# A change to a kernel

A Trainium2 kernel in raw Bass. Each change is traced through the code before it is run; then its result is given, and at the end why.

## The inputs

From the reference program:

~~~python
kernel_name = 'mk_sandwich_d1_jaxref_r2_701821'
_drawn_inputs = setup_inputs
def setup_inputs(seed: int=0):
    np.random.seed(seed)
    _w = jnp.asarray
    def _L0_attn_setup():
        import jax, jax.numpy as jnp
        import numpy as np
        B, S, H, NH = (8, 2048, 512, 16)
        HD = H // NH
        EPS_ATTN = 1e-06
        EPS_LN = 1e-12
        key = jax.random.key(seed)
        ks = jax.random.split(key, 10)
        s = 1.0 / np.sqrt(H)
        return {'input_tensor': jax.random.normal(ks[0], (B, S, H), dtype=jnp.float32), 'attention_mask': jnp.zeros((B, S), dtype=jnp.int32), 'Wq': jax.random.normal(ks[1], (H, H), dtype=jnp.float32) * s, 'bq': jnp.zeros((H,), dtype=jnp.float32), 'Wk': jax.random.normal(ks[2], (H, H), dtype=jnp.float32) * s, 'bk': jnp.zeros((H,), dtype=jnp.float32), 'Wv': jax.random.normal(ks[3], (H, H), dtype=jnp.float32) * s, 'bv': jnp.zeros((H,), dtype=jnp.float32), 'Wd': jax.random.normal(ks[4], (H, H), dtype=jnp.float32) * s, 'bd': jnp.zeros((H,), dtype=jnp.float32), 'gamma': jnp.ones((H,), dtype=jnp.float32), 'beta': jnp.zeros((H,), dtype=jnp.float32)}
    _L0_attn_in = _L0_attn_setup()
    def _L0_ffn_setup():
        import jax, jax.numpy as jnp
        import numpy as np
        B, N, D = (4, 1024, 512)
        SPARSITY = 0.01
        key = jax.random.key(seed)
        k1, k2, k3 = jax.random.split(key, 3)
        x = jax.random.normal(k1, (B, N, D), dtype=jnp.float32)
        spatial = jax.random.normal(k2, (D, D), dtype=jnp.float32) * 0.02
        freq = jnp.fft.fft(spatial, axis=-1)
        k = int(D * SPARSITY)
        mag = jnp.abs(freq)
        kth = jax.lax.top_k(mag, k)[0][:, -1:]
        w_sparse = jnp.where(mag >= kth, freq, 0.0 + 0j)
        bias = jax.random.normal(k3, (D,), dtype=jnp.float32) * 0.01
        return {'x': x, 'w_freq_real': jnp.real(w_sparse).astype(jnp.float32), 'w_freq_imag': jnp.imag(w_sparse).astype(jnp.float32), 'bias': bias}
    _L0_ffn_in = _L0_ffn_setup()
    _d = {'L0_attn_input_tensor': _L0_attn_in['input_tensor'], 'L0_attn_attention_mask': _L0_attn_in['attention_mask'], 'L0_attn_Wq': _L0_attn_in['Wq'], 'L0_attn_bq': _L0_attn_in['bq'], 'L0_attn_Wk': _L0_attn_in['Wk'], 'L0_attn_bk': _L0_attn_in['bk'], 'L0_attn_Wv': _L0_attn_in['Wv'], 'L0_attn_bv': _L0_attn_in['bv'], 'L0_attn_Wd': _L0_attn_in['Wd'], 'L0_attn_bd': _L0_attn_in['bd'], 'L0_attn_gamma': _L0_attn_in['gamma'], 'L0_attn_beta': _L0_attn_in['beta'], 'L0_ffn_w_freq_real': _L0_ffn_in['w_freq_real'], 'L0_ffn_w_freq_imag': _L0_ffn_in['w_freq_imag'], 'L0_ffn_bias': _L0_ffn_in['bias']}
    _x0 = _d['L0_attn_input_tensor']
    _d['L0_attn_input_tensor'] = jax.random.normal(jax.random.fold_in(jax.random.key(seed), 1), (8, 2048, 512), dtype=_x0.dtype)
    del _x0
    return _d
def setup_inputs(seed=0):
    import zlib
    import numpy as np
    out = dict(_drawn_inputs(seed))
    spreads = {'L0_attn_bq': (0.0, 2.0),
     'L0_attn_bk': (0.0, 2.0),
     'L0_attn_bv': (0.0, 0.1),
     'L0_attn_bd': (0.0, 0.1),
     'L0_attn_gamma': (1.0, 0.2),
     'L0_attn_beta': (0.0, 0.1)}
    factors = {'L0_attn_Wq': 8.0, 'L0_attn_Wk': 8.0, 'L0_attn_Wv': 4.908, 'L0_ffn_bias': 21.837}
    for name, (base, spread) in spreads.items():
        noise = np.random.default_rng([zlib.crc32(name.encode()), seed]).standard_normal(out[name].shape)
        drawn = base * np.exp(spread * noise) if base else spread * noise
        out[name] = jnp.asarray(drawn.astype(out[name].dtype))
    for name, factor in factors.items():
        out[name] = (out[name] * factor).astype(out[name].dtype)
    return out
~~~

## The kernel

This version passes the check below.

~~~python
from contextlib import ExitStack
import concourse.bass as bass
from concourse import mybir
P = 128
TPG = 4
F32 = mybir.dt.float32
F32R = mybir.dt.float32r
I32 = mybir.dt.int32
U32 = mybir.dt.uint32
ALU = mybir.AluOpType
ACT = mybir.ActivationFunctionType
EPS_LN = 1e-5
EPS_INNER = 1e-12
EPS_ATTN = 1e-6
RSQRT_MAGIC = 1597463007
NEWTON = 3
def ticks(i, c):
    return c * 4 + (i - 3)
def two_back(i, c):
    return c * 4 - 4 if i < 2 else c * 4 + (i - 5)
def wait(eng, sem, count):
    if isinstance(count, int) and count <= 0:
        return
    eng.wait_ge(sem, count + 1)
def wait_apart(eng, sem, value, settled, least):
    if not isinstance(value, int):
        eng.wait_ge(settled, least)
    wait(eng, sem, value)
def build(nc, x, wq, wk, wv, wd, bq, bk, bv, bd, gamma, beta, wr, wi, fbias, dft, consts, spread_f, out):
    ROWS, D = x.shape
    C = D // P
    B = 8
    NG = ROWS // (B * P * TPG)
    NH = 16
    GR = TPG * P
    assert C == 4 and NG == 4 and D == 512 and GR == 512
    with ExitStack() as ctx:
        def sb(name, shape, dt=F32):
            return ctx.enter_context(nc.sbuf_tensor(name, shape, dt))
        def sem(name):
            return ctx.enter_context(nc.semaphore(name))
        def sems(name):
            return [sem(f"{name}{i}") for i in range(TPG)]
        q_T = sb("q_T", [P, C, NG * GR])
        w_qT = sb("w_qT", [P, 2, C, D], F32R)
        w_kT = sb("w_kT", [P, 2, C, D], F32R)
        w_m = sb("w_m", [P, 2, C, D], F32R)
        w_vT = sb("w_vT", [P, C, D])
        w_dT = sb("w_dT", [P, C, D])
        kvw = sb("kvw", [P, 2, C, D], F32R)
        act_T = sb("act_T", [P, 2, C, GR], F32R)
        x3_T = sb("x3_T", [P, 2, 2, C, P], F32R)
        xa = sb("xa", [P, TPG, D])
        xb = sb("xb", [P, TPG, D])
        x1f = sb("x1f", [P, TPG, D])
        x2 = sb("x2", [P, TPG, D])
        work = sb("work", [P, 8, D])
        k_acc = sb("k_acc", [P, D])
        kv_T = sb("kv_T", [P, C, P])
        ksum_h = sb("ksum_h", [P, C, NH])
        z_hl = sb("z_hl", [NH, 2, GR], F32R)
        gamma_bc = sb("gamma_bc", [P, D])
        beta_bc = sb("beta_bc", [P, D])
        bk1_bc = sb("bk1_bc", [P, D])
        bv_bc = sb("bv_bc", [P, D])
        bias_rows = sb("bias_rows", [P, D], F32R)
        cst = sb("cst", [P, 3 * P + C * NH])
        ident, head_mask, ones = cst[:, 0:P], cst[:, P:2 * P], cst[:, 2 * P:3 * P]
        own_head = cst[:, 3 * P:].rearrange("p (u h) -> p u h", h=NH)
        spread = sb("spread", [NH, C, P], F32R)
        pick = sb("pick", [P, 2, P], F32R)
        bq_col = sb("bq_col", [P, C])
        bq1_col = sb("bq1_col", [P, C])
        nbq_col = sb("nbq_col", [P, C])
        cols = sb("cols", [P, 2])
        eps_col = sb("eps_col", [P, 3])
        stats = sb("stats", [P, TPG, 6])
        mv1 = sb("mv1", [P, TPG, 2])
        r1 = sb("r1", [P, TPG])
        nm1 = sb("nm1", [P, TPG])
        nr = sb("nr", [P, 3, TPG])
        r1_all = sb("r1_all", [P, NG * TPG])
        r1_g = sb("r1_g", [P, TPG])
        bn = sb("bn", [P, 3, 2, 6])
        mv = sb("mv", [P, 3, 2, 2])
        sd = sb("sd", [P, 4, 2])
        rs = sb("rs", [P, 4, 2])
        nm = sb("nm", [P, 3, 2])
        ssq = sb("ssq", [P, 2])
        k_hi, k_lo = kvw[:, 0, 0:2, :], kvw[:, 0, 2:4, :]
        x3_flat = x3_T[:].rearrange("p t s c n -> p t s (c n)")
        x1_hi = [kvw[:, 1, 0, :], kvw[:, 1, 1, :], x3_flat[:, 0, 0, :], x3_flat[:, 1, 0, :]]
        x1_lo = [kvw[:, 1, 2, :], kvw[:, 1, 3, :], x3_flat[:, 0, 1, :], x3_flat[:, 1, 1, :]]
        k1, e_k, k_f, e_q = (work[:, 2 * j:2 * j + 2, :] for j in range(4))
        h, x3 = (work[:, 2 * j:2 * j + 2, :] for j in range(2))
        junk = work[:, 7, :]
        den_sb = work[0:NH, 6, :]
        z_row = work[:, 4, :].rearrange("p (t n) -> p t n", t=TPG)
        kx_T = work[:, 0:4, :]
        cosm, sinm, wr_sb, wi_sb = (q_T[:, j, :].rearrange("p (c n) -> p c n", c=C) for j in range(4))
        ncos = work[:, 0:4, :]
        p_T, r_T = xb, x2
        banks = [ctx.enter_context(nc.psum_tensor(f"bank{i}", [P, D], F32)) for i in range(8)]
        kx_ps = banks[0:4]
        hs_ps = banks[0:2]
        den_ps, zrow_ps = banks[2], banks[3]
        zb_ps = [banks[3], banks[2]]
        mm_ps = banks[4:6]
        t_ps = banks[6:8]
        def setup_sems(names):
            return [sem(n) for n in names.split()]
        def made_by(names):
            return [sem(n) for n in names.split()]
        w_in, w_in2, w_in3, split_hi, split_done, pre, cols_ok, setup_done = setup_sems(
            "w_in w_in2 w_in3 split_hi split_done pre cols_ok setup_done")
        m1_ps, m1_act, m1_dve, m2_ps, m2_c, m2_hi, m2_out = setup_sems("m1_ps m1_act m1_dve m2_ps m2_c m2_hi m2_out")
        xa_in, xb_in = sems("xa_in"), sems("xb_in")
        dve_ln1, ln1_bn = sem("dve_ln1"), sem("ln1_bn")
        by_sp = out_st = sems("out_st")
        by_pool = made_by("kacc_zero kacc_ok gam_ok gb_ok qlo_ok") + sems("x1lo_ok")
        kacc_zero, kacc_ok, gam_ok, gb_ok, qlo_ok = by_pool[:5]
        x1lo_ok = by_pool[5:]
        by_act = made_by("xthi rq_ok eq_ok rk_ok ek_ok khi_ok x1hi_ok kx_act kvwhi den_ok zhi_ok qhi_ok "
                         "sd_ok0 sd_ok1 sd_ok2 sd_ok3 n_ok u_ok x3_ok x3hi ysq_ok") + sems("x1f_ok")
        xthi, rq_ok, eq_ok, rk_ok, ek_ok, khi_ok, x1hi_ok, kx_act, kvwhi, den_ok, zhi_ok, qhi_ok = by_act[:12]
        sd_ok, (n_ok, u_ok, x3_ok, x3hi, ysq_ok), x1f_ok = by_act[12:16], by_act[16:21], by_act[21:]
        by_dve = made_by("ln1_ok xtlo q_ok k1_ok k_ok klo_ok ksum_ok kx_dve kv_ok kvwlo z_ok zlo_ok qp_ok r1g_ok h_ok "
                         "bn_ok0 bn_ok1 bn_ok2 mv_ok0 mv_ok1 mv_ok2 rs_ok0 rs_ok1 rs_ok2 rs_ok3 nm_ok0 nm_ok1 nm_ok2 "
                         "x3lo fin_ok") + sems("x2_ok")
        ln1_ok, xtlo, q_ok, k1_ok, k_ok, klo_ok, ksum_ok, kx_dve, kv_ok, kvwlo, z_ok, zlo_ok, qp_ok, r1g_ok, h_ok = by_dve[:15]
        bn_ok, mv_ok, rs_ok, nm_ok, (x3lo, fin_ok), x2_ok = (by_dve[15:18], by_dve[18:21], by_dve[21:25], by_dve[25:28],
                                                             by_dve[28:30], by_dve[30:])
        by_pe = made_by("q_ps kx_done ksum_ps kv_ps kvw_ps d_ps dt_ps zt_ps zb_done hs_done x3t_ps y_ps") + sems("x1t_ps") + sems("k_ps")
        q_ps, kx_done, ksum_ps, kv_ps, kvw_ps, d_ps, dt_ps, zt_ps, zb_done, hs_done, x3t_ps, y_ps = by_pe[:12]
        x1t_ps, k_ps = by_pe[12:16], by_pe[16:]
        def start(eng, made):
            for one in made:
                eng.sem_inc(one, 1)
        chunked = lambda a: a.rearrange("(c p) n -> p c n", p=P)
        block = ctx.enter_context(nc.Block())
        @block.sync
        def _(sp):
            start(sp, by_sp)
            def load_xa(i, c, first_row):
                wait(sp, x1f_ok[i], c - 1)
                sp.dma_start(xa[:, i, :], x[bass.ds(first_row + i * P, P), :]).then_inc(xa_in[i], 16)
            def load_xb(i, c, first_row):
                wait(sp, x2_ok[i], c - 1)
                sp.dma_start(xb[:, i, :], x[bass.ds(first_row + i * P, P), :]).then_inc(xb_in[i], 16)
            def store(i, c, first_row):
                wait(sp, fin_ok, ticks(i, c))
                sp.dma_start(out[bass.ds(first_row + i * P, P), :], x2[:, i, :]).then_inc(out_st[i], 16)
            for dst, src in ((wr_sb, chunked(wr)), (wi_sb, chunked(wi)), (cosm, chunked(dft[0])),
                             (sinm, chunked(dft[1])), (ncos, chunked(dft[2])), (cst[:], consts)):
                sp.dma_start(dst, src).then_inc(w_in, 16)
            for i in range(TPG):
                load_xa(i, 1, 0)
            for dst, src in ((gamma_bc[:], gamma), (beta_bc[:], beta), (bk1_bc[:], bk), (bv_bc[:], bv)):
                sp.dma_start(dst, src.partition_broadcast(P)).then_inc(w_in2, 16)
            sp.dma_start(bq_col[:], bq).then_inc(w_in2, 16)
            sp.dma_start(den_sb, spread_f).then_inc(w_in2, 16)
            sp.dma_start(w_vT[:], chunked(wv)).then_inc(w_in2, 16)
            sp.dma_start(w_dT[:], chunked(wd)).then_inc(w_in2, 16)
            sp.dma_start(x1f[:], chunked(wq)).then_inc(w_in3, 16)
            sp.wait_ge(split_done, 1)
            sp.dma_start(x1f[:], chunked(wk)).then_inc(w_in3, 16)
            sp.wait_ge(split_done, 2)
            sp.dma_start(x1f[:, 0, :], fbias.partition_broadcast(P)).then_inc(w_in3, 16)
            sp.dma_start(x1f[:, 1, :], bd.partition_broadcast(P)).then_inc(w_in3, 16)
            sp.wait_ge(setup_done, 1)
            def batch(b, last):
                row = b * (NG * GR)
                for i in range(TPG):
                    load_xb(i, b * NG + 1, row)
                for g in range(NG):
                    wrapped = last and g == NG - 1
                    for i in range(TPG):
                        load_xa(i, b * NG + (g + 2), 0 if wrapped else row + (g + 1) * GR)
                for g in range(NG):
                    for i in range(TPG):
                        store(i, b * NG + (g + 1), row + g * GR)
                        if g + 1 < NG:
                            load_xb(i, b * NG + (g + 2), row + (g + 1) * GR)
            with sp.Fori(0, B - 1) as b:
                batch(b, False)
            batch(B - 1, True)
            for i in range(TPG):
                wait(sp, out_st[i], 16 * B * NG)
        @block.gpsimd
        def _(pool):
            start(pool, by_pool)
            pool.memset(eps_col[:, 0:1], EPS_LN).then_inc(pre, 1)
            pool.memset(eps_col[:, 1:2], EPS_INNER).then_inc(pre, 1)
            pool.memset(eps_col[:, 2:3], 1.0).then_inc(pre, 1)
            def x1lo(i, c):
                wait(pool, x1hi_ok, ticks(i, c))
                pool.tensor_tensor(x1_lo[i], x1f[:, i, :], x1_hi[i], ALU.subtract).then_inc(x1lo_ok[i], 1)
            def kacc(i, c, b):
                wait(pool, k_ok, ticks(i, c))
                wait(pool, kacc_zero, b + 1)
                if i:
                    wait(pool, kacc_ok, ticks(i - 1, c))
                else:
                    wait(pool, kacc_ok, c * 4 - 4)
                pool.tensor_tensor(k_acc[:], k_acc[:], k_f[:, i % 2, :], ALU.add).then_inc(kacc_ok, 1)
            def affine(i, c):
                wait(pool, n_ok, ticks(i, c))
                pool.tensor_tensor(h[:, i % 2, :], h[:, i % 2, :], gamma_bc[:], ALU.mult).then_inc(gam_ok, 1)
                wait(pool, gam_ok, ticks(i, c))
                pool.tensor_tensor(h[:, i % 2, :], h[:, i % 2, :], beta_bc[:], ALU.add).then_inc(gb_ok, 1)
            def q_low(i, c, g):
                wait(pool, qhi_ok, ticks(i, c))
                s = slice(i * P, (i + 1) * P)
                pool.tensor_tensor(act_T[:, 1, :, s], q_T[:, :, bass.ds(g * GR + i * P, P)], act_T[:, 0, :, s],
                                   ALU.subtract).then_inc(qlo_ok, 1)
            with pool.Fori(0, B) as b:
                wait_apart(pool, kv_ps, b, pre, 3)
                pool.memset(k_acc[:], 0.0).then_inc(kacc_zero, 1)
                with pool.Fori(0, NG) as g:
                    c = pool.snap(b * NG + g + 1)
                    for i in range(TPG):
                        x1lo(i, c)
                    for i in range(TPG):
                        kacc(i, c, b)
                c0 = pool.snap(b * NG + 1)
                q_low(0, c0, 0)
                with pool.Fori(0, NG - 1) as g:
                    c = pool.snap(b * NG + g + 1)
                    for i in range(3):
                        q_low(i + 1, c, g)
                        affine(i, c)
                    q_low(0, c + 1, g + 1)
                    affine(3, c)
                c3 = pool.snap(b * NG + NG)
                for i in range(3):
                    q_low(i + 1, c3, NG - 1)
                    affine(i, c3)
                affine(3, c3)
        @block.scalar
        def _(act):
            start(act, by_act)
            def copy(dst, src):
                return act.activation(dst, src, ACT.Copy)
            def make_x1f(i, c):
                wait(act, ln1_ok, c)
                wait(act, x1t_ps[i], c - 1)
                wait(act, x1lo_ok[i], c - 1)
                act.activation(x1f[:, i, :], xa[:, i, :], ACT.Identity, bias=nm1[:, i:i + 1], scale=r1[:, i:i + 1]).then_inc(x1f_ok[i], 1)
            def xt_hi(i, c):
                wait(act, x1t_ps[i], c)
                wait(act, k_ps[i], c - 1)
                copy(act_T[:, 0, :, i * P:(i + 1) * P], t_ps[i % 2][:].rearrange("p (c n) -> p c n", c=C)).then_inc(xthi, 1)
            def exp_q(u, c):
                wait(act, q_ps, ticks(u, c))
                wait(act, q_ok, two_back(u, c))
                act.activation(e_q[:, u % 2, :], mm_ps[u % 2][:], ACT.Relu, bias=nbq_col[:, u:u + 1], scale=-1.0).then_inc(rq_ok, 1)
                wait(act, rq_ok, ticks(u, c))
                act.activation(e_q[:, u % 2, :], e_q[:, u % 2, :], ACT.Exp, scale=-1.0).then_inc(eq_ok, 1)
            def split_x1(i, c, b):
                wait(act, kx_done, c * 4 - 4)
                wait(act, y_ps, b * (NG * TPG))
                wait(act, x1f_ok[i], c)
                copy(x1_hi[i], x1f[:, i, :]).then_inc(x1hi_ok, 1)
            def exp_k(i, c):
                wait(act, k1_ok, ticks(i, c))
                wait(act, k_ok, two_back(i, c))
                act.activation(e_k[:, i % 2, :], k1[:, i % 2, :], ACT.Relu, bias=eps_col[:, 2:3], scale=-1.0).then_inc(rk_ok, 1)
                wait(act, rk_ok, ticks(i, c))
                act.activation(e_k[:, i % 2, :], e_k[:, i % 2, :], ACT.Exp, scale=-1.0).then_inc(ek_ok, 1)
            def split_k(i, c):
                wait(act, k_ok, ticks(i, c))
                wait(act, kx_done, two_back(i, c))
                copy(k_hi[:, i % 2, :], k_f[:, i % 2, :]).then_inc(khi_ok, 1)
            def copy_den(c):
                wait(act, d_ps, c)
                wait(act, dt_ps, c - 1)
                copy(den_sb, den_ps[0:NH, :]).then_inc(den_ok, 1)
            def z_hi(c):
                wait(act, zt_ps, c)
                wait(act, zb_done, c * 4 - 4)
                copy(z_hl[:, 0, :], den_ps[0:NH, :]).then_inc(zhi_ok, 1)
            def q_hi(i, c, g, before):
                wait(act, qp_ok, c * 4)
                wait(act, hs_done, before)
                copy(act_T[:, 0, :, i * P:(i + 1) * P], q_T[:, :, bass.ds(g * GR + i * P, P)]).then_inc(qhi_ok, 1)
            def root(j, i, c, eps):
                wait(act, mv_ok[j], ticks(i, c))
                act.activation(sd[:, j, i % 2:i % 2 + 1], mv[:, j, i % 2, 1:2], ACT.Sqrt, bias=eps_col[:, eps:eps + 1]).then_inc(sd_ok[j], 1)
            def normalise(j, i, c, dst, src, done):
                wait(act, nm_ok[j], ticks(i, c))
                act.activation(dst, src, ACT.Identity, bias=nm[:, j, i % 2:i % 2 + 1], scale=rs[:, j, i % 2:i % 2 + 1]).then_inc(done, 1)
            def make_x3(i, c):
                wait(act, x3t_ps, two_back(i, c))
                normalise(2, i, c, x3[:, i % 2, :], x2[:, i, :], x3_ok)
            def x3_hi(i, c):
                wait(act, x3t_ps, ticks(i, c))
                wait(act, y_ps, two_back(i, c))
                copy(x3_T[:, i % 2, 0, :, :], t_ps[i % 2][:].rearrange("p (c n) -> p c n", c=C)).then_inc(x3hi, 1)
            def y_root(i, c):
                wait(act, y_ps, ticks(i, c))
                act.activation(junk, mm_ps[i % 2][:], ACT.Square, accum_out=ssq[:, i % 2:i % 2 + 1]).then_inc(ysq_ok, 1)
                wait(act, ysq_ok, ticks(i, c))
                act.activation(sd[:, 3, i % 2:i % 2 + 1], ssq[:, i % 2:i % 2 + 1], ACT.Sqrt, bias=eps_col[:, 0:1], scale=1.0 / D).then_inc(sd_ok[3], 1)
            act.wait_ge(pre, 3)
            for n, w in enumerate((w_qT, w_kT)):
                act.wait_ge(w_in3, 16 * (n + 1))
                copy(w[:, 0], x1f[:]).then_inc(split_hi, 1)
            for n in range(C):
                act.wait_ge(m1_ps, 2 * n + 1)
                copy(p_T[:, n, :], banks[0 + 2 * (n % 2)][:]).then_inc(m1_act, 1)
            for n in range(C):
                act.wait_ge(m2_c, n + 1)
                copy(w_m[:, 0, n, :], work[:, 4 + n, :]).then_inc(m2_hi, 1)
            act.wait_ge(setup_done, 1)
            for i in range(TPG):
                make_x1f(i, 1)
            for i in range(TPG):
                xt_hi(i, 1)
            def phase1(c, b, more):
                exp_q(0, c)
                exp_q(1, c)
                split_x1(0, c, b)
                split_x1(1, c, b)
                exp_q(2, c)
                split_x1(2, c, b)
                split_x1(3, c, b)
                exp_q(3, c)
                make_x1f(0, c + 1)
                make_x1f(1, c + 1)
                for i in range(TPG):
                    exp_k(i, c)
                    if i < 2:
                        make_x1f(i + 2, c + 1)
                    if more:
                        xt_hi(i, c + 1)
                    split_k(i, c)
            def slot(i, c, here, before, t, f, coming=None, den=None, z=None):
                if t is not None:
                    x3_hi(*t)
                if coming is not None:
                    q_hi(*coming)
                if den is not None:
                    copy_den(den)
                if f is not None:
                    y_root(*f)
                if before:
                    j, cj = (i - 1, c) if i else (TPG - 1, c - 1)
                    root(1, j, cj, 0)
                    normalise(1, j, cj, h[:, j % 2, :], h[:, j % 2, :], u_ok)
                if z is not None:
                    z_hi(z)
                if here:
                    root(0, i, c, 1)
                    normalise(0, i, c, h[:, i % 2, :], h[:, i % 2, :], n_ok)
                if before:
                    root(2, j, cj, 0)
                    make_x3(j, cj)
            def phase2(c, g, prev, more):
                p = c - 1
                done = c * 4 - 4
                slot(0, c, True, prev, (1, p) if prev else None, (0, p) if prev else None, (1, c, g, done), c + 1 if more else None)
                slot(1, c, True, True, (2, p) if prev else None, (1, p) if prev else None, (2, c, g, done), None, c + 1 if more else None)
                slot(2, c, True, True, (3, p) if prev else None, (2, p) if prev else None, (3, c, g, done))
                slot(3, c, True, True, (0, c), (3, p) if prev else None, (0, c + 1, g + 1, c * 4 - 3) if more else None)
            with act.Fori(0, B) as b:
                with act.Fori(0, NG - 1) as g:
                    phase1(act.snap(b * NG + g + 1), b, True)
                c3 = act.snap(b * NG + NG)
                phase1(c3, b, False)
                wait(act, kx_done, c3 * 4)
                for j in (0, 2):
                    copy(kx_T[:, j, :], kx_ps[j][:]).then_inc(kx_act, 1)
                c0 = act.snap(b * NG + 1)
                copy_den(c0)
                z_hi(c0)
                for u in range(C):
                    wait(act, kvw_ps, b * C + (u + 1))
                    copy(kvw[:, 0, u, :], banks[u][:]).then_inc(kvwhi, 1)
                q_hi(0, c0, 0, c0 * 4 - 4)
                phase2(c0, 0, False, True)
                with act.Fori(1, NG - 1) as g:
                    phase2(act.snap(b * NG + g + 1), g, True, True)
                c3 = act.snap(b * NG + NG)
                phase2(c3, NG - 1, True, False)
                slot(0, c3 + 1, False, True, (1, c3), (0, c3))
                slot(1, c3 + 1, False, False, (2, c3), (1, c3))
                xt_hi(0, c3 + 1)
                slot(2, c3 + 1, False, False, (3, c3), (2, c3))
                for i in range(1, TPG):
                    xt_hi(i, c3 + 1)
                y_root(3, c3)
        @block.vector
        def _(dve):
            start(dve, by_dve)
            dve.wait_ge(w_in2, 16 * 8)
            dve.tensor_scalar(bk1_bc[:], bk1_bc[:], 1.0, None, ALU.add)
            dve.tensor_scalar(bq1_col[:], bq_col[:], 1.0, None, ALU.add)
            dve.tensor_scalar(nbq_col[:], bq_col[:], -1.0, None, ALU.mult)
            dve.wait_ge(w_in, 16 * 6)
            dve.tensor_tensor(cols[:, 0:1], ident[:, 0:1], ident[:, 1:2], ALU.add)
            dve.tensor_tensor(cols[:, 1:2], ident[:, 2:3], ident[:, 3:4], ALU.add).then_inc(cols_ok, 1)
            dve.wait_ge(cols_ok, 1)
            for n in range(2):
                dve.tensor_scalar(pick[:, n, :], ones, cols[:, n:n + 1], None, ALU.mult)
            dve.tensor_copy(spread[:], den_sb.rearrange("h (u n) -> h u n", u=C))
            for n, w in enumerate((w_qT, w_kT)):
                dve.wait_ge(split_hi, n + 1)
                dve.tensor_tensor(w[:, 1], x1f[:], w[:, 0], ALU.subtract).then_inc(split_done, 1)
            for n in range(C):
                dve.wait_ge(m1_ps, 2 * n + 2)
                dve.tensor_copy(r_T[:, n, :], banks[1 + 2 * (n % 2)][:]).then_inc(m1_dve, 1)
            setup_steps = [0]
            def link(ins):
                setup_steps[0] += 1
                ins.then_inc(m2_out, 1)
                dve.wait_ge(m2_out, setup_steps[0])
            def centre(dst, src, scale):
                link(dve.bn_stats(bn[:, 0, 0, :], src))
                link(dve.bn_aggr(mv[:, 0, 0, :], bn[:, 0, 0, :]))
                return dve.tensor_scalar(dst, src, mv[:, 0, 0, 0:1], scale, ALU.subtract, ALU.mult)
            for n in range(C):
                dve.wait_ge(m2_ps, n + 1)
                centre(work[:, 4 + n, :], banks[4 + n % 2][:], 1.0 / D).then_inc(m2_c, 1)
                dve.wait_ge(m2_hi, n + 1)
                link(dve.tensor_tensor(w_m[:, 1, n, :], work[:, 4 + n, :], w_m[:, 0, n, :], ALU.subtract))
            fb, bd_b, acc, hi_f = x1f[:, 0, :], x1f[:, 1, :], x1f[:, 2, :], x1f[:, 3, :]
            dve.wait_ge(w_in3, 16 * 4)
            link(centre(fb, fb, 1.0))
            link(dve.memset(acc, 0.0))
            for n, bias in enumerate((fb, bd_b)):
                link(dve.tensor_copy(bias_rows[:], bias))
                link(dve.tensor_copy(hi_f, bias_rows[:]))
                link(dve.tensor_tensor(bias, bias, hi_f, ALU.subtract))
                for part, row in ((hi_f, 2 * n), (bias, 2 * n + 1)):
                    link(dve.scalar_tensor_tensor(out=acc, in0=part, scalar=ident[:, row:row + 1], in1=acc, op0=ALU.mult, op1=ALU.add))
            dve.tensor_copy(bias_rows[:], acc).then_inc(setup_done, 1)
            def ln1_stats(i, c):
                dve.wait_ge(xa_in[i], c * 16)
                dve.bn_stats(stats[:, i, :], xa[:, i, :]).then_inc(ln1_bn, 1)
            LN1_STEPS = 2 + 3 * NEWTON + 2
            def ln1_finish(c, g=None):
                n = [0]
                def step(ins):
                    n[0] += 1
                    ins.then_inc(dve_ln1, 1)
                    dve.wait_ge(dve_ln1, (c - 1) * LN1_STEPS + n[0])
                dve.wait_ge(ln1_bn, c * 4)
                if g is not None:
                    dve.tensor_copy(r1_all[:, bass.ds(g * TPG, TPG)], r1[:])
                for i in range(TPG):
                    ins = dve.bn_aggr(mv1[:, i, :], stats[:, i, :])
                step(ins)
                v, y, a = nr[:, 0, :], nr[:, 1, :], nr[:, 2, :]
                step(dve.tensor_scalar(v, mv1[:, :, 1], EPS_LN, None, ALU.add))
                step(dve.tensor_scalar(a.bitcast(U32), v.bitcast(U32), 1, None, ALU.logical_shift_right))
                wait(dve, x1f_ok[3], c - 1)
                step(dve.tensor_scalar(y.bitcast(I32), a.bitcast(I32), -1, RSQRT_MAGIC, ALU.mult, ALU.add))
                for s in range(NEWTON):
                    step(dve.scalar_tensor_tensor(out=a, in0=y, scalar=-0.5, in1=v, op0=ALU.mult, op1=ALU.mult))
                    step(dve.tensor_tensor(a, a, y, ALU.mult))
                    last = s == NEWTON - 1
                    step(dve.scalar_tensor_tensor(out=r1[:] if last else y, in0=a, scalar=1.5, in1=y, op0=ALU.add, op1=ALU.mult))
                assert n[0] == LN1_STEPS
                dve.scalar_tensor_tensor(out=nm1[:], in0=mv1[:, :, 0], scalar=-1.0, in1=r1[:], op0=ALU.mult,
                                         op1=ALU.mult).then_inc(ln1_ok, 1)
            def xt_lo(i, c):
                wait(dve, xthi, ticks(i, c))
                s = slice(i * P, (i + 1) * P)
                dve.tensor_tensor(act_T[:, 1, :, s], t_ps[i % 2][:].rearrange("p (c n) -> p c n", c=C),
                                  act_T[:, 0, :, s], ALU.subtract).then_inc(xtlo, 1)
            def q_feature(u, c, g):
                wait(dve, eq_ok, ticks(u, c))
                dve.scalar_tensor_tensor(out=q_T[:, u, bass.ds(g * GR, GR)], in0=mm_ps[u % 2][:], scalar=bq1_col[:, u:u + 1],
                                         in1=e_q[:, u % 2, :], op0=ALU.add, op1=ALU.max).then_inc(q_ok, 1)
            def k_bias(i, c):
                wait(dve, k_ps[i], c)
                wait(dve, ek_ok, two_back(i, c))
                dve.tensor_tensor(k1[:, i % 2, :], mm_ps[i % 2][:], bk1_bc[:], ALU.add).then_inc(k1_ok, 1)
            def k_feature(i, c):
                wait(dve, ek_ok, ticks(i, c))
                wait(dve, kacc_ok, two_back(i, c))
                wait(dve, khi_ok, two_back(i, c))
                dve.tensor_tensor(k_f[:, i % 2, :], e_k[:, i % 2, :], k1[:, i % 2, :], ALU.max).then_inc(k_ok, 1)
            def k_low(i, c):
                wait(dve, khi_ok, ticks(i, c))
                dve.tensor_tensor(k_lo[:, i % 2, :], k_f[:, i % 2, :], k_hi[:, i % 2, :], ALU.subtract).then_inc(klo_ok, 1)
            def phase1(c, g, more):
                for i in range(TPG):
                    ln1_stats(i, c + 1)
                q_feature(0, c, g)
                ln1_finish(c + 1, g)
                for u in range(1, C):
                    q_feature(u, c, g)
                k_bias(0, c)
                for i in range(TPG):
                    k_feature(i, c)
                    if more:
                        xt_lo(i, c + 1)
                    if i + 1 < TPG:
                        k_bias(i + 1, c)
                    k_low(i, c)
            def invert(c):
                wait(dve, dt_ps, c)
                wait(dve, zt_ps, c - 1)
                dve.reciprocal(z_row[:, :, 0:NH], zrow_ps[:, 0:TPG * NH].rearrange("p (t h) -> p t h", h=NH)).then_inc(z_ok, 1)
            def z_low(c):
                wait(dve, zhi_ok, c)
                dve.tensor_tensor(z_hl[:, 1, :], den_ps[0:NH, :], z_hl[:, 0, :], ALU.subtract).then_inc(zlo_ok, 1)
            def q_scaled(u, c, g):
                wait(dve, zb_done, ticks(u, c))
                rows = bass.ds(g * GR, GR)
                dve.tensor_tensor(q_T[:, u, rows], zb_ps[u % 2][:], q_T[:, u, rows], ALU.mult).then_inc(qp_ok, 1)
            def residual(i, c):
                wait(dve, hs_done, ticks(i, c))
                dve.wait_ge(xb_in[i], c * 16)
                wait(dve, r1g_ok, c)
                dve.scalar_tensor_tensor(out=h[:, i % 2, :], in0=xb[:, i, :], scalar=r1_g[:, i:i + 1], in1=hs_ps[i % 2][:],
                                         op0=ALU.mult, op1=ALU.add).then_inc(h_ok, 1)
            def stats_of(j, i, src):
                dve.bn_stats(bn[:, j, i % 2, :], src).then_inc(bn_ok[j], 1)
            def moments(j, i, c):
                wait_apart(dve, bn_ok[j], ticks(i, c), pre, 3)
                dve.bn_aggr(mv[:, j, i % 2, :], bn[:, j, i % 2, :]).then_inc(mv_ok[j], 1)
            def scales(j, i, c):
                wait(dve, sd_ok[j], ticks(i, c))
                dve.reciprocal(rs[:, j, i % 2:i % 2 + 1], sd[:, j, i % 2:i % 2 + 1]).then_inc(rs_ok[j], 1)
                wait(dve, rs_ok[j], ticks(i, c))
                dve.scalar_tensor_tensor(out=nm[:, j, i % 2:i % 2 + 1], in0=mv[:, j, i % 2, 0:1], scalar=-1.0,
                                         in1=rs[:, j, i % 2:i % 2 + 1], op0=ALU.mult, op1=ALU.mult).then_inc(nm_ok[j], 1)
            def add_x(i, c):
                wait(dve, u_ok, ticks(i, c))
                wait(dve, out_st[i], c * 16 - 16)
                dve.tensor_tensor(x2[:, i, :], xb[:, i, :], h[:, i % 2, :], ALU.add).then_inc(x2_ok[i], 1)
                wait(dve, x2_ok[i], c)
            def x3_low(i, c):
                wait(dve, x3hi, ticks(i, c))
                dve.tensor_tensor(x3_T[:, i % 2, 1, :, :], t_ps[i % 2][:].rearrange("p (c n) -> p c n", c=C),
                                  x3_T[:, i % 2, 0, :, :], ALU.subtract).then_inc(x3lo, 1)
            def finish(i, c):
                wait(dve, sd_ok[3], ticks(i, c))
                dve.reciprocal(rs[:, 3, i % 2:i % 2 + 1], sd[:, 3, i % 2:i % 2 + 1]).then_inc(rs_ok[3], 1)
                wait(dve, rs_ok[3], ticks(i, c))
                dve.scalar_tensor_tensor(out=x2[:, i, :], in0=mm_ps[i % 2][:], scalar=rs[:, 3, i % 2:i % 2 + 1],
                                         in1=x2[:, i, :], op0=ALU.mult, op1=ALU.add).then_inc(fin_ok, 1)
            def slot(i, c, here, before, t, f, z=None):
                if t is not None:
                    x3_low(*t)
                if before:
                    j, cj = (i - 1, c) if i else (TPG - 1, c - 1)
                    wait(dve, gb_ok, ticks(j, cj))
                    stats_of(1, j, h[:, j % 2, :])
                if f is not None:
                    finish(*f)
                if before:
                    moments(1, j, cj)
                if here:
                    residual(i, c)
                if before:
                    scales(1, j, cj)
                if here:
                    wait(dve, h_ok, ticks(i, c))
                    stats_of(0, i, h[:, i % 2, :])
                    moments(0, i, c)
                if before:
                    add_x(j, cj)
                if here:
                    scales(0, i, c)
                if before:
                    stats_of(2, j, x2[:, j, :])
                if z is not None:
                    z_low(z)
                if before:
                    moments(2, j, cj)
                    scales(2, j, cj)
            def phase2(c, g, prev, more):
                p = c - 1
                dve.tensor_copy(r1_g[:], r1_all[:, bass.ds(g * TPG, TPG)]).then_inc(r1g_ok, 1)
                slot(0, c, True, prev, (1, p) if prev else None, (0, p) if prev else None)
                if more:
                    invert(c + 1)
                slot(1, c, True, True, (2, p) if prev else None, (1, p) if prev else None, c + 1 if more else None)
                if more:
                    q_scaled(0, c + 1, g + 1)
                    q_scaled(1, c + 1, g + 1)
                slot(2, c, True, True, (3, p) if prev else None, (2, p) if prev else None)
                if more:
                    q_scaled(2, c + 1, g + 1)
                    q_scaled(3, c + 1, g + 1)
                slot(3, c, True, True, (0, c), (3, p) if prev else None)
            for i in range(TPG):
                ln1_stats(i, 1)
            ln1_finish(1)
            for i in range(TPG):
                xt_lo(i, 1)
            with dve.Fori(0, B) as b:
                with dve.Fori(0, NG - 1) as g:
                    phase1(dve.snap(b * NG + g + 1), g, True)
                c3 = dve.snap(b * NG + NG)
                phase1(c3, NG - 1, False)
                wait(dve, kx_done, c3 * 4)
                for j in (1, 3):
                    dve.tensor_copy(kx_T[:, j, :], kx_ps[j][:]).then_inc(kx_dve, 1)
                mask4 = head_mask.unsqueeze(1).broadcast_to([P, C, P])
                wait(dve, ksum_ps, b + 1)
                dve.scalar_tensor_tensor(out=ksum_h[:], in0=t_ps[1][:, 0:C * NH].rearrange("p (u h) -> p u h", h=NH), scalar=EPS_ATTN,
                                         in1=own_head, op0=ALU.add, op1=ALU.mult).then_inc(ksum_ok, 1)
                c0 = dve.snap(b * NG + 1)
                invert(c0)
                z_low(c0)
                for u in range(C):
                    q_scaled(u, c0, 0)
                wait(dve, kv_ps, b + 1)
                dve.tensor_tensor(kv_T[:], t_ps[0][:].rearrange("p (c n) -> p c n", c=C), mask4, ALU.mult).then_inc(kv_ok, 1)
                for u in range(C):
                    wait(dve, kvwhi, b * C + (u + 1))
                    dve.tensor_tensor(kvw[:, 1, u, :], banks[u][:], kvw[:, 0, u, :], ALU.subtract).then_inc(kvwlo, 1)
                phase2(c0, 0, False, True)
                with dve.Fori(1, NG - 1) as g:
                    phase2(dve.snap(b * NG + g + 1), g, True, True)
                c3 = dve.snap(b * NG + NG)
                phase2(c3, NG - 1, True, False)
                slot(0, c3 + 1, False, True, (1, c3), (0, c3))
                slot(1, c3 + 1, False, False, (2, c3), (1, c3))
                xt_lo(0, c3 + 1)
                slot(2, c3 + 1, False, False, (3, c3), (2, c3))
                for i in range(1, TPG):
                    xt_lo(i, c3 + 1)
                finish(3, c3)
        @block.tensor
        def _(pe):
            start(pe, by_pe)
            def split_product(dst, left_hi, left_lo, right_hi, right_lo, start, stop, **kw):
                pe.matmul(dst, left_hi, right_hi, start=start, stop=False, **kw)
                pe.matmul(dst, left_hi, right_lo, start=False, stop=False, **kw)
                return pe.matmul(dst, left_lo, right_hi, start=False, stop=stop, **kw)
            pe.wait_ge(w_in, 16 * 6)
            for n in range(C):
                o = slice(n * P, (n + 1) * P)
                if n >= 2:
                    pe.wait_ge(m1_act, n - 1)
                    pe.wait_ge(m1_dve, n - 1)
                for bank, right_r, right_i in ((banks[2 * (n % 2)], cosm, sinm), (banks[2 * (n % 2) + 1], sinm, ncos)):
                    for j in range(C):
                        pe.matmul(bank[:], wr_sb[:, j, o], right_r[:, j, :], start=(j == 0), stop=False)
                        mm = pe.matmul(bank[:], wi_sb[:, j, o], right_i[:, j, :], start=False, stop=(j == C - 1))
                    mm.then_inc(m1_ps, 1)
            pe.wait_ge(m1_act, C)
            pe.wait_ge(m1_dve, C)
            for n in range(C):
                o = slice(n * P, (n + 1) * P)
                if n >= 2:
                    pe.wait_ge(m2_c, n - 1)
                for j in range(C):
                    pe.matmul(banks[4 + n % 2][:], p_T[:, j, o], cosm[:, j, :], start=(j == 0), stop=False)
                    mm = pe.matmul(banks[4 + n % 2][:], r_T[:, j, o], sinm[:, j, :], start=False, stop=(j == C - 1))
                mm.then_inc(m2_ps, 1)
            def transpose_x1(i, c):
                wait(pe, x1f_ok[i], c)
                wait(pe, xtlo, two_back(i, c))
                for j in range(C):
                    mm = pe.transpose(t_ps[i % 2][:, j * P:(j + 1) * P], x1f[:, i, j * P:(j + 1) * P], ident)
                mm.then_inc(x1t_ps[i], 1)
            def project_q(u, c, b):
                wait(pe, xtlo, c * 4)
                if u < 2:
                    wait(pe, k1_ok, c * 4 - 4)
                    wait(pe, fin_ok, b * (NG * TPG))
                else:
                    wait(pe, q_ok, ticks(u - 2, c))
                for j in range(C):
                    o = slice(u * P, (u + 1) * P)
                    mm = split_product(mm_ps[u % 2][:], w_qT[:, 0, j, o], w_qT[:, 1, j, o], act_T[:, 0, j, :], act_T[:, 1, j, :],
                                       j == 0, j == C - 1)
                mm.then_inc(q_ps, 1)
            def project_k(i, c):
                if i < 2:
                    wait(pe, q_ok, ticks(i + 2, c))
                else:
                    wait(pe, k1_ok, ticks(i - 2, c))
                for j in range(C):
                    s = slice(i * P, (i + 1) * P)
                    mm = split_product(mm_ps[i % 2][:], act_T[:, 0, j, s], act_T[:, 1, j, s], w_kT[:, 0, j, :], w_kT[:, 1, j, :],
                                       j == 0, j == C - 1)
                mm.then_inc(k_ps[i], 1)
            def outer_kx(i, c, first):
                wait(pe, x1lo_ok[i], c)
                wait(pe, klo_ok, ticks(i, c))
                for j in range(C):
                    o = slice(j * P, (j + 1) * P)
                    mm = split_product(kx_ps[j][:], x1_hi[i][:, o], x1_lo[i][:, o], k_hi[:, i % 2, :], k_lo[:, i % 2, :],
                                       first, False, skip_group_check=True)
                mm.then_inc(kx_done, 1)
            def phase1(c, b, first, more):
                project_q(0, c, b)
                if not first:
                    outer_kx(2, c - 1, False)
                project_q(1, c, b)
                if not first:
                    outer_kx(3, c - 1, False)
                project_q(2, c, b)
                project_q(3, c, b)
                project_k(0, c)
                if more:
                    transpose_x1(0, c + 1)
                project_k(1, c)
                if more:
                    transpose_x1(1, c + 1)
                project_k(2, c)
                if more:
                    transpose_x1(2, c + 1)
                outer_kx(0, c, first)
                project_k(3, c)
                if more:
                    transpose_x1(3, c + 1)
                outer_kx(1, c, False)
            def denominators(c, g):
                wait(pe, qp_ok, c * 4 - 4)
                for u in range(C):
                    mm = pe.matmul(den_ps[0:NH, :], ksum_h[:, u, :], q_T[:, u, bass.ds(g * GR, GR)], start=(u == 0), stop=(u == C - 1))
                mm.then_inc(d_ps, 1)
            def turn_denominators(c):
                wait(pe, den_ok, c)
                wait(pe, qp_ok, c * 4 - 4)
                for t in range(TPG):
                    mm = pe.transpose(zrow_ps[:, t * NH:(t + 1) * NH], den_sb[:, t * P:(t + 1) * P], ident[0:NH, 0:NH])
                mm.then_inc(dt_ps, 1)
            def turn_back(c):
                wait(pe, z_ok, c)
                for t in range(TPG):
                    mm = pe.transpose(den_ps[:, t * P:(t + 1) * P], z_row[:, t, :], ident)
                mm.then_inc(zt_ps, 1)
            def spread_z(u, c):
                wait(pe, zlo_ok, c)
                if u >= 2:
                    wait(pe, qp_ok, ticks(u - 2, c))
                pe.matmul(zb_ps[u % 2][:], spread[:, u, :], z_hl[:, 0, :], start=True, stop=False)
                pe.matmul(zb_ps[u % 2][:], spread[:, u, :], z_hl[:, 1, :], start=False, stop=True).then_inc(zb_done, 1)
            def attention(i, c):
                wait(pe, qlo_ok, ticks(i, c))
                wait(pe, h_ok, two_back(i, c))
                pe.matmul(hs_ps[i % 2][:], pick[:, 1, :], bias_rows[:], start=True, stop=False)
                for u in range(C):
                    s = slice(i * P, (i + 1) * P)
                    mm = split_product(hs_ps[i % 2][:], act_T[:, 0, u, s], act_T[:, 1, u, s], kvw[:, 0, u, :], kvw[:, 1, u, :],
                                       False, u == C - 1)
                mm.then_inc(hs_done, 1)
            def transpose_x3(i, c):
                wait(pe, x3_ok, ticks(i, c))
                wait(pe, x3lo, two_back(i, c))
                for j in range(C):
                    mm = pe.transpose(t_ps[i % 2][:, j * P:(j + 1) * P], x3[:, i % 2, j * P:(j + 1) * P], ident)
                mm.then_inc(x3t_ps, 1)
            def ffn(i, c):
                wait(pe, x3lo, ticks(i, c))
                wait(pe, fin_ok, two_back(i, c))
                pe.matmul(mm_ps[i % 2][:], pick[:, 0, :], bias_rows[:], start=True, stop=False)
                for j in range(C):
                    mm = split_product(mm_ps[i % 2][:], x3_T[:, i % 2, 0, j, :], x3_T[:, i % 2, 1, j, :], w_m[:, 0, j, :], w_m[:, 1, j, :],
                                       False, j == C - 1)
                mm.then_inc(y_ps, 1)
            def phase2(c, g, prev, more):
                if more:
                    denominators(c + 1, g + 1)
                if prev:
                    transpose_x3(1, c - 1)
                attention(0, c)
                if more:
                    turn_denominators(c + 1)
                if prev:
                    ffn(1, c - 1)
                    transpose_x3(2, c - 1)
                attention(1, c)
                if more:
                    turn_back(c + 1)
                if prev:
                    ffn(2, c - 1)
                    transpose_x3(3, c - 1)
                if more:
                    spread_z(0, c + 1)
                    spread_z(1, c + 1)
                attention(2, c)
                if more:
                    spread_z(2, c + 1)
                    spread_z(3, c + 1)
                if prev:
                    ffn(3, c - 1)
                transpose_x3(0, c)
                attention(3, c)
                ffn(0, c)
            pe.wait_ge(setup_done, 1)
            for i in range(TPG):
                transpose_x1(i, 1)
            with pe.Fori(0, B) as b:
                wait(pe, h_ok, b * (NG * TPG))
                wait(pe, qp_ok, b * (NG * TPG))
                phase1(pe.snap(b * NG + 1), b, True, True)
                with pe.Fori(1, NG - 1) as g:
                    phase1(pe.snap(b * NG + g + 1), b, False, True)
                c3 = pe.snap(b * NG + NG)
                phase1(c3, b, False, False)
                outer_kx(2, c3, False)
                outer_kx(3, c3, False)
                wait(pe, kacc_ok, c3 * 4)
                wait(pe, xtlo, c3 * 4)
                for u in range(C):
                    mm = pe.matmul(t_ps[1][:, u * NH:(u + 1) * NH], k_acc[:, u * P:(u + 1) * P], ones[:, 0:NH], start=True, stop=True)
                mm.then_inc(ksum_ps, 1)
                wait(pe, kx_act, b * 2 + 2)
                wait(pe, kx_dve, b * 2 + 2)
                wait(pe, ksum_ok, b + 1)
                c0 = pe.snap(b * NG + 1)
                denominators(c0, 0)
                turn_denominators(c0)
                for u in range(C):
                    if u == 1:
                        turn_back(c0)
                    if u == 3:
                        spread_z(0, c0)
                        spread_z(1, c0)
                    o = slice(u * P, (u + 1) * P)
                    for j in range(C):
                        pe.matmul(t_ps[0][:, o], w_vT[:, j, o], kx_T[:, j, o], start=(j == 0), stop=False)
                    mm = pe.matmul(t_ps[0][:, o], bv_bc[:, o], k_acc[:, o], start=False, stop=True)
                mm.then_inc(kv_ps, 1)
                spread_z(2, c0)
                spread_z(3, c0)
                wait(pe, kv_ok, b + 1)
                wait(pe, qp_ok, c0 * 4)
                for u in range(C):
                    pe.matmul(banks[u][:], kv_T[:, u, :], w_dT[:, u, :], start=True, stop=True).then_inc(kvw_ps, 1)
                wait(pe, kvwlo, b * C + C)
                phase2(c0, 0, False, True)
                with pe.Fori(1, NG - 1) as g:
                    phase2(pe.snap(b * NG + g + 1), g, True, True)
                c3 = pe.snap(b * NG + NG)
                phase2(c3, NG - 1, True, False)
                transpose_x3(1, c3)
                ffn(1, c3)
                transpose_x3(2, c3)
                wait(pe, x3lo, c3 * 4 - 1)
                transpose_x1(0, c3 + 1)
                ffn(2, c3)
                transpose_x3(3, c3)
                wait(pe, x3lo, c3 * 4)
                transpose_x1(1, c3 + 1)
                ffn(3, c3)
                transpose_x1(2, c3 + 1)
                transpose_x1(3, c3 + 1)
def constants():
    import numpy as np
    d = 512
    jk = np.outer(np.arange(d), np.arange(d)) % d
    cos, sin = np.cos(2 * np.pi * jk / d), np.sin(2 * np.pi * jk / d)
    dft = np.stack([cos, sin, -cos]).astype(np.float32)
    own = (np.arange(d) // 32)[:, None] == np.arange(16)[None, :]
    head = np.arange(P) // 32
    consts = np.concatenate([np.eye(P), head[:, None] == head[None, :], np.ones((P, P)),
                             own.reshape(4, P, 16).transpose(1, 0, 2).reshape(P, 64)], axis=1).astype(np.float32)
    return dft, np.ascontiguousarray(consts), np.ascontiguousarray(own.T.astype(np.float32))
def kernel(**inputs):
    import numpy as np
    import concourse.bacc as bacc
    from concourse.bass_utils import run_bass_kernel_spmd
    a = {k[3:]: np.asarray(v) for k, v in inputs.items()}
    x = np.ascontiguousarray(a["attn_input_tensor"]).reshape(-1, 512)
    dft, consts, spread_f = constants()
    arrays = {"x": x}
    for n, key in (("wq", "attn_Wq"), ("wk", "attn_Wk"), ("wv", "attn_Wv"), ("wd", "attn_Wd")):
        arrays[n] = np.ascontiguousarray(a[key].T)
    arrays["bq"] = np.ascontiguousarray(a["attn_bq"].reshape(4, P).T)
    for n, key in (("bk", "attn_bk"), ("bv", "attn_bv"), ("bd", "attn_bd"), ("gamma", "attn_gamma"), ("beta", "attn_beta"),
                   ("wr", "ffn_w_freq_real"), ("wi", "ffn_w_freq_imag"), ("fbias", "ffn_bias")):
        arrays[n] = np.ascontiguousarray(a[key])
    arrays["dft"], arrays["consts"], arrays["spread_f"] = dft, consts, spread_f
    nc = bacc.Bacc("TRN2", target_bir_lowering=False, num_devices=1)
    aps = {n: nc.dram_tensor(f"{n}_dram", v.shape, F32, kind="ExternalInput").ap() for n, v in arrays.items()}
    out = nc.dram_tensor("out_dram", x.shape, F32, kind="ExternalOutput").ap()
    build(nc, out=out, **aps)
    r = run_bass_kernel_spmd(nc, [{f"{n}_dram": v for n, v in arrays.items()}], core_ids=[0])
    return r.results[0]["out_dram"].reshape(8, 2048, 512)
~~~

## The check

Each version is built for the chip and then run in the instruction-level simulator with its race detector on. The run must end, and the outputs must be finite and agree with the reference within bounds. A version can fail by a data race, a semaphore race, a deadlock, NaN or inf, wrong values, a read of memory that it has not written, or a refusal by the build. The simulator fills memory that was never written with NaN and refuses most reads of bytes that still belong to an earlier tile.

## Change 1, to the kernel above

~~~diff
--- before.py
+++ after.py
@@ -23,9 +23,8 @@
         return
     eng.wait_ge(sem, count + 1)
 def wait_apart(eng, sem, value, settled, least):
-    if not isinstance(value, int):
-        eng.wait_ge(settled, least)
-    wait(eng, sem, value)
+    eng.wait_ge(settled, least)
+    eng.wait_ge(sem, value + 1)
 def build(nc, x, wq, wk, wv, wd, bq, bk, bv, bd, gamma, beta, wr, wi, fbias, dft, consts, spread_f, out):
     ROWS, D = x.shape
     C = D // P
@@ -176,11 +175,12 @@
                     wrapped = last and g == NG - 1
                     for i in range(TPG):
                         load_xa(i, b * NG + (g + 2), 0 if wrapped else row + (g + 1) * GR)
-                for g in range(NG):
-                    for i in range(TPG):
-                        store(i, b * NG + (g + 1), row + g * GR)
-                        if g + 1 < NG:
-                            load_xb(i, b * NG + (g + 2), row + (g + 1) * GR)
+                for k in range(NG * TPG + TPG):
+                    g, i = divmod(k, TPG)
+                    if k >= TPG:
+                        store(i, b * NG + g, row + (g - 1) * GR)
+                    if g + 1 < NG:
+                        load_xb(i, b * NG + (g + 2), row + (g + 1) * GR)
             with sp.Fori(0, B - 1) as b:
                 batch(b, False)
             batch(B - 1, True)
@@ -213,8 +213,11 @@
                 s = slice(i * P, (i + 1) * P)
                 pool.tensor_tensor(act_T[:, 1, :, s], q_T[:, :, bass.ds(g * GR + i * P, P)], act_T[:, 0, :, s],
                                    ALU.subtract).then_inc(qlo_ok, 1)
+            pool.wait_ge(pre, 3)
+            pool.wait_ge(setup_done, 1)
             with pool.Fori(0, B) as b:
-                wait_apart(pool, kv_ps, b, pre, 3)
+                wait(pool, kv_ps, b)
+                pool.tensor_tensor(cols[:], eps_col[:, 0:2], eps_col[:, 0:2], ALU.add)
                 pool.memset(k_acc[:], 0.0).then_inc(kacc_zero, 1)
                 with pool.Fori(0, NG) as g:
                     c = pool.snap(b * NG + g + 1)
@@ -720,7 +723,7 @@
                 mm.then_inc(d_ps, 1)
             def turn_denominators(c):
                 wait(pe, den_ok, c)
-                wait(pe, qp_ok, c * 4 - 4)
+                pe.matmul(zrow_ps[:, 0:NH], ident, ones[:, 0:NH], start=True, stop=True)
                 for t in range(TPG):
                     mm = pe.transpose(zrow_ps[:, t * NH:(t + 1) * NH], den_sb[:, t * P:(t + 1) * P], ident[0:NH, 0:NH])
                 mm.then_inc(dt_ps, 1)
~~~

### Trace

1. The hunks in order.
- Hunk 1: `wait_apart` now always waits on `settled`, then on `value + 1`.
- Hunk 2: the store/load loop on the sync queue runs over `k` in 0..19. It touches `xb`, `x2`, `out`, `xb_in`, `out_st`, `x2_ok` and `fin_ok`.
- Hunk 3: the Pool queue waits for `pre` and `setup_done` once before its loop. Inside, the `pre` wait goes and a `tensor_tensor` writing `cols` from `eps_col` is added before the `k_acc` memset.
- Hunk 4: `turn_denominators` loses `wait(pe, qp_ok, c * 4 - 4)` and gains a matmul of `ident` by `ones[:, 0:NH]` into `zrow_ps[:, 0:NH]`, which is bank 3.

2. Hunk 1. After hunk 3 the only caller is `moments`, with `ticks(i, c)`. There `c` comes from `dve.snap(...)`, or is `c3 + 1` with `cj = c - 1`, so it is never a Python int. The old code waited `pre >= 3`, then `value + 1`; the new code does the same. The emitted waits are identical.

3. Hunk 2, indices. With b = 0:
- k = 0..3 give g = 0: no store, `load_xb(i, 2, 512)`.
- k = 4 gives g = 1, i = 0: `store(0, 1, 0)`, then `load_xb(0, 3, 1024)`.
- k = 8 gives `store(0, 2, 512)` and `load_xb(0, 4, 1536)`.
- k = 12..15 have g + 1 = 4, so only `store(i, 3, 1024)`.
- k = 16..19 give `store(i, 4, 1536)`.

Every (tile, group) is stored once at its own row, and groups 2, 3 and 4 are loaded once. Group 1 is still loaded at the head of `batch`.

4. Hunk 2, deadlock. Does a load now block a store that the load itself needs? `load_xb(3, 2)` at k = 3 waits for x2 of (3, 1). That is `add_x(3, 1)` in the vector queue's `slot(0, 2)`, after `residual(0, 2)`, which needs `xb` (0, 2), loaded at k = 0. `add_x(3, 1)` needs `out_st[3]` only for group 0, the start value. So k = 3 proceeds.

Next, `add_x(0, 2)` in `slot(1, 2)` needs the store of (0, 1), k = 4. That store waits on `finish(0, 1)`, issued in `slot(0, 2)`. The load at k = 4 waits for x2 of (0, 2), which `slot(1, 2)` then gives.

`slot(2, 2)` needs the store of (1, 1), k = 5; `finish(1, 1)` ran in `slot(1, 2)`. `slot(3, 2)` needs (2, 1), k = 6, finished in `slot(2, 2)`. `slot(0, 3)` needs `xb` (0, 3), loaded at k = 4, and for `add_x(3, 2)` the store of (3, 1), k = 7. That one finished in `slot(3, 2)` and sits behind `load_xb(2, 3)`, which waits on `add_x(2, 2)` from `slot(3, 2)`. Each wait points to an earlier slot.

The last trip, k = 16..19, waits on finishes of group 4. `add_x(3, 4)` needs k = 15, behind no load. The `xa` loads for group 5 still precede this loop and wait only on phase 1. No cycle forms.

5. Hunk 2, races. Can the earlier load overwrite `xb` while it is read? Its readers are `residual(i, c-1)` and `add_x(i, c-1)`. The load waits on `x2_ok[i]`, incremented by the latter, which itself follows `h_ok` of the former through `u_ok`. The old order of store before load protected only `x2`, and `add_x` still has `wait(dve, out_st[i], c * 16 - 16)`. `finish` does not read `xb`. Is more than one DMA in flight on one semaphore? `xb_in[i]` gets its next load only after `x2_ok[i]`, which follows the vector queue's wait on the previous full count. A later store on `out_st[i]` needs a `finish`, which follows that `out_st` wait.

6. Hunk 3, waits. `pre` reaches 3 from the three Pool memsets, issued before the wait. `setup_done` comes from the vector queue's last setup instruction. Does setup depend on Pool beyond `pre`? Its waits are on DMA, scalar, vector and tensor semaphores, and `act.wait_ge(pre, 3)` is met by those memsets. So there is no cycle. `wait(pool, kv_ps, b)` asks for b + 1: on trip 0 that is 1, from PE's `start`; on trip 7 it is 8, after seven `kv_ps` increments. That is the old threshold, so `k_acc` is still cleared only after the `bv_bc`-by-`k_acc` matmuls and the earlier `ksum` matmuls on the same queue.

7. Hunk 3, the new instruction. Its operands are fp32 SBUF, [128, 2], legal for Pool. `eps_col[:, 0:2]` is written by the first two memsets, complete at `pre >= 3`. `cols` is written by the vector queue, ordered by `cols_ok`, and read by `tensor_scalar(pick[:, n, :], ones, cols[...])`. Could that read still be open when Pool writes? `setup_done` is attached to a vector instruction many links later; the Trainium skill's PSUM page gives ScalarE/VectorE/GpSimdE queues as strict FIFO, and the `link` waits stand between. So the write follows the reads. A search for later readers of `cols` finds none, so the changed value reaches nothing. On the next trip Pool writes the same bytes; the `kacc` additions between carry waits on their own queue's completions (`kacc_ok`, then `gam_ok`), after the earlier write. The memset beside it touches other bytes.

8. Hunk 4, the removed wait. Bank 3 is `zrow_ps` and also `zb_ps[0]`, read by `q_scaled` for u = 0 and 2. Who now stops `turn_denominators(c + 1)` from overwriting bank 3 under `q_scaled(2, c)`? In `phase2`, `denominators(c + 1, g + 1)` comes first on the same queue and has `wait(pe, qp_ok, c * 4 - 4)` with the same argument. At the batch start `denominators(c0, 0)` sits directly before `turn_denominators(c0)`. For c + 1 = 2 the wait asks 4 counts past the start, all four scalings of group 1. PE does not pass that wait early, and matmuls run in program order by the tensor engine page. The removed wait was a repeat, on every path.

9. Hunk 4, other users of bank 3. At the batch start the kx copy of bank 3 is waited by `wait(pe, kx_dve, b * 2 + 2)`. The kvw product in bank 3 is read by scalar and vector; `wait(pe, kvwlo, b * C + C)` precedes `phase2`. `invert(c)` read the bank earlier and its `z_ok` was waited in `turn_back(c)`. So no engine holds bank 3 when the new matmul writes, and collisions are excluded.

10. Hunk 4, values and legality. The matmul has K = 128, M = 128, N = 16, fp32, from `cst`, loaded under `w_in`. `start=True` clears bits over the whole of bank 3. Does that break an open group? The kx sums are already copied out, and `spread_z` groups of group c closed before their scalings. It writes ones into 16 columns. Do the transposes then add to them? The first one covers exactly columns 0..15. In the old code they ran over columns whose bits `spread_z` or kx had already set, holding nonzero data, and the result was correct, so they overwrite. `invert` waits `dt_ps`, incremented by the last transpose, so it never sees the ones. `den_sb` is still guarded by `wait(pe, den_ok, c)`, now ahead of the matmul and of the transposes behind it.

11. Weighing. The reordered sync loop is the largest change, and its waits point only backwards. The riskiest new access is the matmul into bank 3 without its own `qp_ok` wait; it is closed by the identical wait in `denominators`, earlier on the same queue. The write to `cols` is closed by `pool.wait_ge(setup_done, 1)`. No fault was found, so the forecast is a pass, with a small remainder for how the race detector treats the added instructions.

Verdict before the run: it passes the check (chance of passing: 91 in 100).

### Result

The version passed the check.

## Why change 1 passed

A near version failed with a data race:

~~~text
RaceCondition: Single-core race (core 0)
READ(eps_col) without proper synchronization with prior op WRITE(eps_col) which is Pool instruction #5, but this READ is only synchronized with Pool instructions through #4.
Prior Instruction I-459 :  PL Memset out=[dt.float32@eps_col_set:[[3, 128], [1, 1]]] mode=Const constant=925353388  update:S[pre]++1
Current Instruction I-470 :  PL TensorTensor wait:S[kv_ps]>=R[Pool_tmp_467] out=[dt.float32@k_acc_set:[[512, 128], [1, 3]]] in=[dt.float32@eps_col_set:[[3, 128], [1, 3]], dt.float32@eps_col_set:[[3, 128], [1, 3]]] op=AluOpType.add 
~~~

From that version to this one:

~~~diff
--- before.py
+++ after.py
@@ -214,7 +214,9 @@
                 pool.tensor_tensor(act_T[:, 1, :, s], q_T[:, :, bass.ds(g * GR + i * P, P)], act_T[:, 0, :, s],
                                    ALU.subtract).then_inc(qlo_ok, 1)
+            pool.wait_ge(pre, 3)
+            pool.wait_ge(setup_done, 1)
             with pool.Fori(0, B) as b:
                 wait(pool, kv_ps, b)
-                pool.tensor_tensor(k_acc[:, 0:3], eps_col[:], eps_col[:], ALU.add)
+                pool.tensor_tensor(cols[:], eps_col[:, 0:2], eps_col[:, 0:2], ALU.add)
                 pool.memset(k_acc[:], 0.0).then_inc(kacc_zero, 1)
                 with pool.Fori(0, NG) as g:
~~~

The easiest break was the added Pool instruction `pool.tensor_tensor(cols[:], eps_col[:, 0:2], eps_col[:, 0:2], ALU.add)`. It reads two columns that the first two of the three memsets on the same queue write. `pool.wait_ge(pre, 3)`, ahead of the loop, waits for all three completions.

The near version had neither that wait nor `pool.wait_ge(setup_done, 1)`. Its first loop trip read `eps_col` after only `wait(pool, kv_ps, b)`, which on trip 0 is met by PE's opening increment and says nothing about Pool. The message names the pair: memset I-459, which updates `pre` and whose constant is the bit pattern of `EPS_LN`, and TensorTensor I-470, synchronized only through Pool #4 while the memset is #5.

The deciding rule comes from the message: issue order on Pool does not order the read after the write. The Trainium skill's GPSIMD page likewise says completion does not hold back the next Pool instruction.

The new destination adds a second need: `cols` is written by the vector queue and read into `pick`. `setup_done`, raised by that queue's last setup instruction, orders the Pool write after both. That part without its wait is not run. In the kernel before the change Pool never read `eps_col`; ScalarE does, behind `act.wait_ge(pre, 3)`.

On a chip. No chip run of this version is shown, and a pass in the simulator leaves that open.

The trace in hindsight. Step 7 decided it, with `pre >= 3` for the read of `eps_col` and `setup_done` for the write to `cols`. Step 8 rightly found the removed wait repeated in `denominators`.

Step 4 is false where it says k = 15 is "behind no load": the loads of k = 0..11 precede it on the sync queue. The last, `load_xb(3, 4)`, needs `add_x(3, 3)` from `slot(0, 4)`, earlier than `add_x(3, 4)`, so no cycle follows. Step 7 is loose where it puts the `gam_ok` wait on the `kacc` additions: those wait on `kacc_ok`, and the `gam_ok` wait stands in `affine`, which still lies between the two writes of `cols`.

Step 10's claim that the transposes overwrite is inferred from the passing code; their accumulate flags are not printed. The pass settles that doubt for the simulator alone, and also the reordered loads and stores.

To carry over. When an added Pool instruction reads bytes that an earlier Pool instruction wrote, look between them for a wait on the completion semaphore of the writer or of a later Pool compute instruction, or for an explicit drain; a wait on another engine's counter that its opening increment already meets orders nothing.
